# A change to a kernel

A Trainium2 kernel in raw Bass. Each change is traced through the code before it is run; then its result is given, and at the end why.

## The inputs

From the reference program:

~~~python
kernel_name = 'mk_perceiver_d2_seqx_r8_75a08e'
~~~

The reference program's inputs, by name, type and shape:

~~~text
x: float32 [8, 32, 256]
ctx_2048: float32 [8, 512, 256]
mask_BxS2_bk0: bool [8, 512]
L0_xattn_ln_w: float32 [256]
L0_xattn_ln_b: float32 [256]
L0_xattn_wq: float32 [2048, 256]
L0_xattn_wq_scale: float32 []
L0_xattn_q_in_scale: float32 [256]
L0_xattn_wqx: float32 [2048, 256]
L0_xattn_wqx_scale: float32 []
L0_xattn_qx_in_scale: float32 [256]
L0_xattn_wk: float32 [1024, 256]
L0_xattn_wk_scale: float32 []
L0_xattn_k_in_scale: float32 [256]
L0_xattn_wv: float32 [1024, 256]
L0_xattn_wv_scale: float32 []
L0_xattn_v_in_scale: float32 [256]
L0_xattn_w_kv_x: float32 [2048, 256]
L0_xattn_qln_w: float32 [128]
L0_xattn_qln_b: float32 [128]
L0_xattn_kln_w: float32 [128]
L0_xattn_kln_b: float32 [128]
L0_xattn_qxln_w: float32 [128]
L0_xattn_qxln_b: float32 [128]
L0_xattn_kxln_w: float32 [128]
L0_xattn_kxln_b: float32 [128]
L0_xattn_wproj: float32 [256, 4096]
L0_xattn_proj_w_scale: float32 []
L0_xattn_proj_in_scale: float32 []
L0_xattn_proj_smooth: float32 [4096]
L0_attn_Wxproj: float32 [129, 256]
L0_attn_Winproj: float32 [64, 256]
L0_attn_Woutproj: float32 [256, 64]
L0_attn_conv_w: float32 [256, 1, 4]
L0_attn_conv_b: float32 [256]
L0_attn_A_log: float32 [64]
L0_attn_D: float32 [256]
L0_ffn_Wr: float32 [256, 8]
L0_ffn_Wg: float32 [8, 256, 256]
L0_ffn_Wu: float32 [8, 256, 256]
L0_ffn_Wd: float32 [8, 256, 256]
L1_attn_Wq: float32 [256, 256]
L1_attn_Wk: float32 [256, 64]
L1_attn_Wv: float32 [256, 64]
L1_attn_Wo: float32 [256, 256]
L1_ffn_lut: float32 [16]
L1_ffn_gate_idx: int32 [688, 256]
L1_ffn_up_idx: int32 [688, 256]
L1_ffn_down_idx: int32 [256, 688]
~~~

## The kernel

This version passes the check below. Parts that the changes do not touch are left out, as marked.

~~~python
from contextlib import ExitStack
import concourse.bass as bass
from concourse import mybir
fp32 = mybir.dt.float32
fp32r = mybir.dt.float32r
bf16 = mybir.dt.bfloat16
u16 = mybir.dt.uint16
u8 = mybir.dt.uint8
i32 = mybir.dt.int32
ALU = mybir.AluOpType
ACT = mybir.ActivationFunctionType
AX = mybir.AxisListType.X
DS = bass.DynSlice
B, S, C, NK = 8, 32, 256, 512
T = B * S
TT, CT, KT = T // 128, C // 128, NK // 128
G, HPG, D = 8, 2, 128
NH = G * HPG
# ... lines 19 to 45 left out
WORDS = [
    ("consts", NCONST, FRONT, LATE), ("vec", NVEC, FRONT, LATE), ("small", 960, FRONT, LATE),
    ("x", TT * C, FRONT, LATE), ("A_first", NH * C, FRONT, TAIL),
    ("A_last", NH * C, FRONT, LOOP), ("ctxT_ring", 2 * CT * NK, FRONT, LAST), ("ctx_ring", 2 * KT * C, FRONT, LAST),
# ... lines 50 to 57 left out
    ("s", 2 * KT * NK, LOOP, LAST, "wch"), ("catx", NH * T, LOOP, LAST, "zu"),
    ("px", CT * NH * 64, LOOP, LAST, "catc"), ("qtmp", 1280, LOOP, LAST, "catc"),
    ("vecs", 5 * NK, LOOP, LAST, "raw"), ("ctx_hi1", CT * NK, LOOP, LAST, "raw"),
    ("keys", B * KT * C, TAIL, LATE, "catc"),
# ... lines 62 to 97 left out
def build(nc, io, out):
    ctx = ExitStack()
    with ctx:
# ... lines 101 to 128 left out
        def bank(n, *dims):
            v = PS[:, n * 512:(n + 1) * 512]
            if len(dims) == 2:
                return v[:, 0:dims[0] * dims[1]].rearrange("p (a b) -> p a b", a=dims[0])
            if len(dims) == 3:
                return v[:, 0:dims[0] * dims[1] * dims[2]].rearrange("p (a b c) -> p a b c", a=dims[0], b=dims[1])
            return v
# ... lines 136 to 154 left out
        ssq, krs0, krs = small(2, KT, G), small(KT, G), small(2, KT, G)
        kvar, knt, eps = small(KT, G), small(KT, G), small(1)
        mcol, mbeta, mshift, offset = small(4), small(4), small(4), small(B, 4)
        lut_gap = small(LUTN // 2)
        pscale = small(1)
# ... lines 160 to 180 left out
        catc_ready = sem("catc_ready")
        wpc_hi_ready, wpc_split = sem("wpc_hi_ready"), sem("wpc_split")
# ... lines 183 to 193 left out
        core_full, core_added = sem("core_full"), sem("core_added")
# ... lines 195 to 203 left out
        bits_ready, lut_leaf, lut_term = (sem(n) for n in ("bits_ready", "lut_leaf", "lut_term"))
# ... lines 205 to 235 left out
        def act_rstd(act, step, n, k, src=None, scale=1.0):
# ... lines 237 to 243 left out
        def round_fp8(step, n, dst):
# ... lines 245 to 248 left out
            return nc.vector.tensor_tensor(dst, y_bf[:, 0:n], m_bf[:, 0:n], ALU.subtract)
# ... lines 250 to 253 left out
        wpc = buf("zu", NH, C)
# ... lines 255 to 264 left out
        wpc_hi, wpc_lo = buf("lutw", NH, C, dtype=fp32r), buf("zu", NH, C, dtype=fp32r)
# ... lines 266 to 269 left out
        keysr = [buf("ctx_ring", KT, C), buf("ctx_ring", KT, C, skip=KT * C)]
        sS = [buf("s", KT, NK), buf("s", KT, NK, skip=KT * NK)]
# ... lines 272 to 280 left out
        wpx = buf("A_first", NH, C)
        wpx_lo, wpx_hi = buf("A_first", NH, C, dtype=fp32r), buf("beta", NH, C, dtype=fp32r)
        betaT = buf("qfront", 4, T)
        wk_hi, wk_lo = buf("wkc", CT, G * D, dtype=fp32r), buf("wkT", CT, G * D, dtype=fp32r)
        ctx_hi = [buf("ctx_hi0", CT, NK, dtype=fp32r), buf("ctx_hi1", CT, NK, dtype=fp32r)]
        ctx_lo = [buf("ctxT_ring", CT, NK, skip=k * CT * NK, dtype=fp32r) for k in range(2)]
        A_hi = buf("A_hi", CT, NK, dtype=fp32r)
        A_lo = buf("A", B, CT, NH * S, dtype=fp32r)
        SCALE = D ** -0.5
        def score_bank(b, t, *dims):
            return bank((2, 3, 2, 3)[t] if isinstance(b, int) and b == 0 else (2, 3, 7, 2)[t], *dims)
        busy = consts[:, 0:256].bitcast(bf16)
        def keep_clock(n, nb):
# ... lines 294 to 301 stand in the diff
                if prev:
                    mix(b - 1, 1 - k, 1)
                    total(b - 1)
                spread(b)
                if pair is not None:
                    values(pair, 0)
                    values(pair, 1)
                if late_pair is not None:
                    keys(b + 1, 1 - k, range(2))
                    values(late_pair, 0)
                    values(late_pair, 1)
                    keys(b + 1, 1 - k, range(2, KT))
                elif more:
                    keys(b + 1, 1 - k)
            def scores(b, k, tiles=range(KT)):
                pe.wait_ge(ctx_split, b + 1)
                pe.wait_ge(A_split, b + 1)
                if not (isinstance(b, int) and b < 2):
                    pe.wait_ge(sum_read, b - 1)
                for t in tiles:
                    if t == 1 and isinstance(b, int) and b == 0:
                        pe.wait_ge(low_read, 1)
                    elif t == 1 and isinstance(b, int) and b == B - 1:
# ... lines 325 to 332 stand in the diff
                    elif t == 3:
                        pe.wait_ge(scaled, 4 * b + 1)
                    lo = A_lo[:, b, :, :] if isinstance(b, int) else A_lo[:, DS(b, 1), :, :].rearrange(
                        "p o c m -> p (o c) m")
                    product(score_bank(b, t), k, t, A_hi, lo).then_inc(st_full, 1)
            def keys(b, k, tiles=range(KT)):
                pe.wait_ge(ctx_split, b + 1)
                for t in tiles:
                    n = 4 * b + t
                    for hf in range(2):
                        if not (isinstance(b, int) and n == 0):
                            pe.wait_ge(sq_ready, 2 * n + hf - 1)
                        last = product(bank(hf), k, t, wk_hi[:, :, hf * 512:hf * 512 + 512],
                                       wk_lo[:, :, hf * 512:hf * 512 + 512])
                        last.then_inc(kx_full, 1)
# ... lines 348 to 354 left out
            def maxima(b):
                pe.wait_ge(mxf_ready, b + 1)
                if not (isinstance(b, int) and b == 0):
                    pe.wait_ge(shifted, b)
                for j in range(4):
                    last = nc.tensor.transpose(bank(4, 4, 128)[:, j, :], mx[:, j * 128:j * 128 + 128], ident)
                last.then_inc(tr_full, 1)
            def spread(b):
                pe.wait_ge(m_ready, b + 1)
                for j in range(4):
                    last = nc.tensor.transpose(bank(4, 4, 128)[:, j, :], mshift[:, j:j + 1].broadcast_to([128, 128]), ident)
                last.then_inc(mb_full, 1)
            def mix(b, k, c):
                if c == 0:
                    pe.wait_ge(p_ready, b + 1)
# ... lines 370 to 375 stand in the diff
                last.then_inc(pctx, 1)
            def total(b):
                pe.wait_ge(psum_ready, b + 1)
# ... lines 379 to 388 stand in the diff
                            cat = catc[:, i, j * 128:j * 128 + 128]
                            nc.tensor.matmul(o[:, j, :], cat, wpc_hi[:, i, :], start=i == 0 and j == 0, stop=False,
                                             skip_group_check=True)
                            last = nc.tensor.matmul(o[:, j, :], cat, wpc_lo[:, i, :], start=False, stop=i == NH - 1,
                                                    skip_group_check=True)
                if i == NH - 1:
                    last.then_inc(core_full, 1)
            def project_out(j, heads, after):
                pe.wait_ge(catx_ready, after)
                for i in heads:
                    if j == 0 and i % 4 == 0:
                        pe.wait_ge(wpx_split, i // 4 + 1)
# ... lines 401 to 405 left out
            def values(p, hf):
# ... lines 407 to 409 left out
                else:
                    pe.wait_ge(scaled, 28 if isinstance(p, int) and p == 2 else 8 * p + 16)
# ... lines 412 to 420 left out
            keys(0, 0, range(1))
            scores_core(4)
            keys(0, 0, range(1, 2))
            mix_core(3)
            keys(0, 0, range(2, 3))
            scores(0, 0, range(1))
            mix_core(4)
            keys(0, 0, range(3, KT))
            scores(0, 0, range(1, 2))
            keys(1, 1, range(1))
            scores(0, 0, range(2, KT))
            project_core((0,))
# ... lines 433 to 443 stand in the diff
            def values_of(k, nb, groups):
                for g in groups:
                    for c in range(CT):
                        last = nc.tensor.matmul(bank(nb)[:, g * 64:(g + 1) * 64], wvT[:, c, g * D:(g + 1) * D],
                                                px[:, c, 2 * g:2 * g + 2, k * S:(k + 1) * S],
                                                start=c == 0, stop=c == CT - 1)
                last.then_inc(v_full, 1)
            step(6, 0, late_pair=2)
            step(7, 1, more=False)
            pe.wait_ge(sq_ready, 8 * B)
            project_out(0, range(NH), 4)
            mix(7, 1, 0)
# ... lines 456 to 469 left out
        def loop_act(act, self_step, read_queries, core_exponentials, smooth):
# ... lines 471 to 473 left out
            def squares(b, k, t):
                n = 4 * b + t
                if t == 0 and not (isinstance(b, int) and b < 2):
                    act.wait_ge(krs_ready, b - 1)
                for hf in range(2):
                    act.wait_ge(kx_full, 2 * n + hf + 1)
                    if not (isinstance(b, int) and n == 0):
                        act.wait_ge(sq_ready, 2 * n + hf - 1)
                    for g in range(4):
                        last = nc.scalar.activation(sq[:, (4 * hf + g) * D:(4 * hf + g + 1) * D],
                                                    bank(hf)[:, g * D:(g + 1) * D], ACT.Square,
                                                    accum_out=ssq[:, k, t, 4 * hf + g:4 * hf + g + 1])
                    last.then_inc(sq_ready, 1)
            def key_rstd(b, k):
                act.wait_ge(sq_ready, 8 * b + 8)
                if not (isinstance(b, int) and b == 0):
                    act.wait_ge(krs_ready, b)
# ... lines 491 to 496 stand in the diff
                    for m in range(3):
                        leaf(act, b - 1, m)
                if prev:
                    inverse(b - 1)
# ... lines 501 to 507 stand in the diff
            def exponentials(b, k):
                act.wait_ge(shifted, b + 1)
                nc.scalar.activation(sS[k], sS[k], ACT.Exp, scale=SCALE).then_inc(p_ready, 1)
            def inverse(b):
                act.wait_ge(sum_full, b + 1)
                self_step(nc.scalar.activation(R, bank(2), ACT.Ln))
                nc.scalar.activation(R, R, ACT.Exp, scale=-1.0).then_inc(r_ready, 1)
            read_queries()
            core_exponentials(0)
            squares(0, 0, 0)
            squares(0, 0, 1)
            core_exponentials(1)
            smooth(0)
            squares(0, 0, 2)
            split_context(1, 1)
            squares(0, 0, 3)
            key_rstd(0, 0)
            smooth(1)
            step(0, 0, prev=False)
# ... lines 527 to 537 left out
            step(7, 1, more=False, next_context=False)
# ... lines 539 to 541 left out
        def leaf(act, k, m):
            if k == 0:
                act.wait_ge(bits_ready, m + 1)
            elif k == 1:
# ... lines 546 to 558 left out
        def loop_pool(pool, self_step):
# ... lines 560 to 564 left out
            for i in range(4):
                nc.gpsimd.tensor_copy(wpc_hi[:, 4 * i:4 * i + 4, :], wpc[:, 4 * i:4 * i + 4, :]).then_inc(wpc_hi_ready, 1)
# ... lines 567 to 570 left out
        def lo_of_A(dve, b):
            dve.wait_ge(A_hi_ready, b + 1)
            nc.vector.tensor_tensor(A_lo[:, b, :, :], A[:, b, :, :], A_hi, ALU.subtract).then_inc(A_split, 1)
        def lo_of_context(dve, b, k):
            dve.wait_ge(ctx_hi_ready, b + 1)
            nc.vector.tensor_tensor(ctx_lo[k], ctxT[k], ctx_hi[k], ALU.subtract).then_inc(ctx_split, 1)
        def low_bits(dve, self_step, m):
            dve.wait_ge(ld_idx[m], 16)
            self_step(nc.vector.tensor_scalar(low_bit[:, m, :].bitcast(u16), idx[:, m, :].bitcast(u16), 0x0101, None,
                                              ALU.bitwise_and))
        def even_part(m):
            packed = idx[:, m, :].bitcast(u16)
            nc.vector.tensor_scalar(packed, packed, 0xFEFE, None, ALU.bitwise_and).then_inc(bits_ready, 1)
        def loop_dve(dve, self_step, quantize_core):
            def score_tiles(b, k):
                for t in range(KT):
# ... lines 587 to 591 left out
                                            krs[:, k, t, :].unsqueeze(2).broadcast_to([128, G, 64]), ALU.mult)\
                        .then_inc(scaled, 1)
                    if t > 0:
                        dve.wait_ge(scaled, n + 1)
                        top = nc.vector.tensor_tensor(mx, sS[k][:, 0, :] if t == 1 else mx, sS[k][:, t, :], ALU.max)
                        if t < KT - 1:
                            self_step(top)
                        else:
                            top.then_inc(mxf_ready, 1)
            def split_weights():
                for i in range(4):
                    dve.wait_ge(wpx_hi_ready, i + 1)
                    nc.vector.tensor_tensor(wpx_lo[:, 4 * i:4 * i + 4, :], wpx[:, 4 * i:4 * i + 4, :],
# ... lines 605 to 613 stand in the diff
                if pair is not None:
                    read_values(pair, 0)
                    quantize_values(pair, 0)
                if next_context:
                    lo_of_context(dve, b + 2, k)
                if b == 4:
                    split_weights()
                term(dve, b - 1, 1)
                if pair is not None:
                    read_values(pair, 1)
                    quantize_values(pair, 1)
                term(dve, b - 1, 2)
                if late_pair is not None:
                    for hf in range(2):
# ... lines 628 to 658 stand in the diff
                dve.wait_ge(beta_turned, 1)
            def key_scale(b, k):
                dve.wait_ge(sq_ready, 8 * b + 8)
                self_step(nc.vector.tensor_scalar(kvar, ssq[:, k], 1.0 / D, EPS, ALU.mult, ALU.add))
                dve.wait_ge(krstd_ready, b + 1)
                self_step(nc.vector.tensor_tensor(knt, krs0, krs0, ALU.mult))
                self_step(nc.vector.scalar_tensor_tensor(knt, knt, -0.5, kvar, ALU.mult, ALU.mult))
                nc.vector.scalar_tensor_tensor(krs[:, k], knt, 1.5, krs0, ALU.add, ALU.mult).then_inc(krs_ready, 1)
                dve.wait_ge(krs_ready, b + 1)
            def sums(b, k):
                dve.wait_ge(p_ready, b + 1)
                if not (isinstance(b, int) and b == 0):
                    dve.wait_ge(sum_full, b)
                self_step(nc.vector.tensor_tensor(ps2, sS[k][:, 0:2, :], sS[k][:, 2:4, :], ALU.add))
                nc.vector.tensor_tensor(ps2[:, 0, :], ps2[:, 0, :], ps2[:, 1, :], ALU.add).then_inc(psum_ready, 1)
            def maxima(b):
# ... lines 675 to 677 left out
                nc.vector.tensor_tensor(mshift, mbeta, offset[:, b, :], ALU.subtract).then_inc(m_ready, 1)
            def shift(b, k):
                dve.wait_ge(mb_full, b + 1)
                nc.vector.tensor_tensor(sS[k], sS[k], bank(4).unsqueeze(1).broadcast_to([128, KT, 512]), ALU.subtract)\
                    .then_inc(shifted, 1)
            def normalise(b, k):
# ... lines 684 to 688 left out
                if k == 0 and not (isinstance(b, int) and b == 0):
# ... lines 690 to 700 left out
                                        .broadcast_to([128, 8, 64]), ALU.mult).then_inc(v_read, 1)
            def quantize_values(p, hf):
                heads = slice(8 * hf, 8 * hf + 8)
                dve.wait_ge(v_read, 2 * p + hf + 2)
                self_step(nc.vector.tensor_scalar(y_q, y_q, FP8_MAX, -FP8_MAX, ALU.min, ALU.max))
                dst = catx[:, heads, DS(2 * S * p, 2 * S)]
                self_step(nc.vector.tensor_scalar(e_q.bitcast(u16), y_q.bitcast(u16), 0x7F80,
                                                  None, ALU.bitwise_and))
                self_step(nc.vector.tensor_scalar(m_q, e_q, FP8_MIN_NORMAL, ROUND, ALU.max,
                                                  ALU.mult))
                self_step(nc.vector.tensor_tensor(y_q, y_q, m_q, ALU.add))
                nc.vector.tensor_tensor(dst, y_q.rearrange("p (a q) -> p a q", a=8),
                                        m_q.rearrange("p (a q) -> p a q", a=8), ALU.subtract)\
# ... lines 714 to 720 stand in the diff
            step(4, 0)
            step(5, 1, pair=1)
            step(6, 0, next_context=False, late_pair=2)
            score_tiles(7, 1)
            sums(6, 0)
            maxima(7)
            shift(7, 1)
            normalise(6, 0)
            sums(7, 1)
            dve.wait_ge(core_added, 1)
            def quantize_heads(b, nb, heads):
                dve.wait_ge(catx_ready, 6 if b == 6 else 7 + heads.start // 8)
                n = heads.stop - heads.start
# ... lines 734 to 741 left out
                nc.vector.tensor_tensor(catx[:, heads, b * S:(b + 1) * S], y.rearrange("p (a q) -> p a q", a=n),
                                        m.rearrange("p (a q) -> p a q", a=n), ALU.subtract).then_inc(catx_ready, 1)
# ... lines 744 to 759 left out
            for hf in range(2):
                dve.wait_ge(v_full, 8 + hf)
                quantize_heads(7, 7 if hf else 3, slice(8 * hf, 8 * hf + 8))
                if hf == 0:
                    dve.wait_ge(proj_out, 1)
                    nc.vector.scalar_tensor_tensor(x[:, 0, :], bank(0)[:, 0:C], pscale, x[:, 0, :], ALU.mult,
# ... lines 766 to 768 left out
        keysT_all, keys_all = buf("keysT", CT, B, NK), buf("keys", B, KT, C)
# ... lines 770 to 796 left out
        pT = buf("probs", TT, KT * 128, skip=TT * NK)
# ... lines 798 to 814 left out
        ld_w = {n: sem("ld_" + n) for n in ("ssm", "keysT", "keys", "mask", "rot")}
# ... lines 816 to 822 left out
        mask_ready, sc_full, sc_shift, sc_exp, pt_full, pt_ready, read_full = (sem(n) for n in (
            "mask_ready", "sc_full", "sc_shift", "sc_exp", "pt_full", "pt_ready", "read_full"))
        qkv_full, rot_ready, v_ready, rsc_full, rsc_shift, rsc_exp, rp_ready, rmix_full, oT_ready, wo_full = (
            sem(n) for n in ("qkv_full", "rot_ready", "v_ready", "rsc_full", "rsc_shift", "rsc_exp", "rp_ready",
                             "rmix_full", "oT_ready", "wo_full"))
        ffn_full, ffn_silu, ffn_ready, ffn_out, stored = (sem(n) for n in (
            "ffn_full", "ffn_silu", "ffn_ready", "ffn_out", "stored"))
        oT_ready_act, pt_ready_act = sem("oT_ready_act"), sem("pt_ready_act")
        XC = {"proj": 1, "ssm": 2, "moe": 3, "read": 5, "rot": 7, "ffn": 9}
        ITEMS = [(e, (0, 1)) for e in range(NE - 2)] + [(e, (j,)) for j in range(TT) for e in (NE - 2, NE - 1)]
        def tokens(halves):
            return slice(128 * halves[0], 128 * halves[-1] + 128)
        def same_place(n):
# ... lines 836 to 842 stand in the diff
        FFN_PARTS = ((0, 4), (4, 6))
        def tail_sync(sp):
            sp.wait_ge(st_full, 28)
            sp.dma_start(w_ssm, io["ssm_in"]).then_inc(ld_w["ssm"], 16)
            sp.dma_start(w_ssmo, io["ssm_out"]).then_inc(ld_w["ssm"], 16)
            sp.dma_start(wr, io["router"]).then_inc(ld_w["ssm"], 16)
            sp.wait_ge(kx_full, 64)
            for e in range(4):
                sp.dma_start(wgu[e], io["gate_up"][e]).then_inc(ld_e[e], 16)
            sp.wait_ge(st_full, 32)
            sp.dma_start(wdn, io["down"]).then_inc(ld_down, 16)
            sp.wait_ge(loop_over, 3)
# ... lines 855 to 861 left out
            for b in range(4):
                sp.dma_start(keys_all[:, b, :, :], io["ctx"][b]).then_inc(ld_w["keys"], 16)
            for e in range(4, NE):
                sp.wait_ge(gu_full, 2 * (e - 4) + 2)
                sp.dma_start(wgu[e - 4], io["gate_up"][e]).then_inc(ld_e[e - 4], 16)
                sp.dma_start(keys_all[:, e, :, :], io["ctx"][e]).then_inc(ld_w["keys"], 16)
# ... lines 868 to 876 left out
        def tail_pe(pe):
            def turn_half(k, j):
                pe.wait_ge(ln_done, 2 * k + j)
                for c in range(CT):
                    last = nc.tensor.transpose(bank(TURNED[k, j], CT, 128)[:, c, :], h[:, j, c * 128:c * 128 + 128], ident)
                last.then_inc(turned, 1)
            turn_half(1, 0)
            keep_clock(8, 7)
# ... lines 885 to 910 left out
            keep_clock(11, 6)
# ... lines 912 to 979 left out
            def turn_probs(j):
                pe.wait_ge(sc_exp, j + 1)
                for t in range(KT):
                    last = nc.tensor.transpose(bank(PROBED[j], KT, 128)[:, t, :], pr[:, j, t * 128:t * 128 + 128], ident)
                last.then_inc(pt_full, 1)
            def read_mix(j):
                pe.wait_ge(pt_ready_act, j + 1)
                for t in range(KT):
                    for b in range(4 * j, 4 * j + 4):
                        q0 = 32 * (b % 4)
                        last = nc.tensor.matmul(bank(READ[j])[q0:q0 + 32, 0:C], pT[:, j, t * 128 + q0:t * 128 + q0 + 32],
                                                keys_all[:, b, t, :], start=t == 0, stop=t == KT - 1,
# ... lines 992 to 999 left out
            pe.wait_ge(ld_w["keys"], 16 * B)
# ... lines 1001 to 1032 left out
            def rotary_mix(j):
                rpv = rs_.rearrange("p (j g h a) q -> p g j a h q", g=4, j=TT, h=2)
                pe.wait_ge(v_ready, TT)
# ... lines 1036 to 1041 left out
                                                    vr[q0:q0 + 32, j, 128 * a + 32 * g:128 * a + 32 * g + 32],
                                                    rpv[q0:q0 + 32, g, j, a], start=a == 0, stop=a == 1)
                last.then_inc(rmix_full, 1)
            def rotary_out(j):
                pe.wait_ge(oT_ready_act, j + 1)
                for h2 in range(2):
                    last = nc.tensor.matmul(bank(PROJECTED[j])[:, 0:C], oT[:, h2, j * 128:j * 128 + 128], wo_r[:, h2, :],
                                            start=h2 == 0, stop=h2 == 1)
                last.then_inc(wo_full, 1)
            turn_half(4, 0)
            pe.wait_ge(sc_shift, 2)
            pe.wait_ge(ld_w["rot"], 64)
            rotary_inputs(0)
# ... lines 1055 to 1061 stand in the diff
            turn_half(5, 0)
            def ffn_in(j, p, m):
                t = slice(128 * j, 128 * j + 128)
                i0, i1 = FFN_PARTS[p]
                o = bank(HIDDEN[j][2 * p + m], 4, 128)
                for i in range(i0, i1):
                    for c in range(CT):
                        w0 = c * IPAD + i * 128
                        last = nc.tensor.matmul(o[:, i - i0, :], lutw[:, m, w0:w0 + 128], hT[:, c, t],
                                                start=c == 0, stop=c == CT - 1)
                last.then_inc(ffn_full, 1)
            def ffn_down(j, p):
                i0, i1 = FFN_PARTS[p]
                pe.wait_ge(ffn_ready, 2 * j + p + 1)
                for i in range(i0, i1):
                    last = nc.tensor.matmul(bank(SUMMED[j])[:, 0:C], hm[:, i, j * 128:j * 128 + 128],
                                            lutw[:, 2, i * C:(i + 1) * C], start=i == 0, stop=i == IT - 1,
# ... lines 1079 to 1084 stand in the diff
            pe.wait_ge(hT_ready, 8)
            ffn_in(0, 0, 0)
            rotary_out(1)
            ffn_in(0, 0, 1)
            ffn_in(0, 1, 0)
            ffn_in(0, 1, 1)
            pe.wait_ge(lut_added[2], 16 * (LUTN // 2 - 1))
            ffn_down(0, 0)
            turn_half(5, 1)
            ffn_down(0, 1)
            pe.wait_ge(hT_ready, 9)
            ffn_in(1, 0, 0)
            ffn_in(1, 0, 1)
# ... lines 1098 to 1101 left out
        def tail_act(act, step):
# ... lines 1103 to 1160 left out
            def copy_values(j):
                act.wait_ge(qkv_full, 3 * j + 3)
                nc.scalar.activation(vr[:, j, :], bank(VALUED[j])[:, 0:256], ACT.Copy).then_inc(v_ready, 1)
# ... lines 1164 to 1209 left out
        def tail_dve(dve, step):
            def norm():
                dve.wait_ge(x_ready, XC["ssm"])
                stats(dve, step, TT, [x[:, j, :] for j in range(TT)], 8)
                for j in range(TT):
                    nc.vector.tensor_scalar(h[:, j, :], x[:, j, :], mv[:, j, 0:1], rs[:, j:j + 1],
                                            ALU.subtract, ALU.mult).then_inc(ln_done, 1)
# ... lines 1217 to 1221 left out
            def first_normal(j):
                dve.wait_ge(ln_rstd, 7 + j)
                newton(dve, step, rs[:, j:j + 1], rs0[:, j:j + 1], var[:, j:j + 1], nt[:, j:j + 1])
                nc.vector.tensor_scalar(h[:, j, :], x[:, j, :], mv[:, j, 0:1], rs[:, j:j + 1], ALU.subtract, ALU.mult)\
                    .then_inc(ln_done, 1)
            def pad_half(j):
                dve.wait_ge(turned, j + 1)
                return nc.vector.tensor_copy(hpad[:, :, 4 * j:4 * j + 4, 3:S + 3], bank(TURNED[1, j], CT, 4, S))
            def read_turned(j):
                dve.wait_ge(turned, 3 + j)
                nc.vector.tensor_copy(hT[:, :, j * 128:j * 128 + 128], bank(TURNED[2, j], CT, 128)).then_inc(hT_ready, 1)
# ... lines 1233 to 1237 left out
            nc.vector.scalar_tensor_tensor(x[:, 1, :], bank(1)[:, 0:C], pscale, x[:, 1, :], ALU.mult, ALU.add)\
# ... lines 1239 to 1271 left out
            def lo_of_experts(e):
                dve.wait_ge(gu_hi_ready, e + 1)
                nc.vector.tensor_tensor(wgu_lo[e % 4], wgu[e % 4], wgu_hi[e % 2], ALU.subtract).then_inc(gu_split, 1)
# ... lines 1275 to 1280 left out
            for j in range(TT):
                t = slice(128 * j, 128 * j + 128)
                dve.wait_ge(hT_hi_ready, 1 + j)
                nc.vector.tensor_tensor(hT_lo[:, :, t], hT[:, :, t], hT_hi[:, :, t], ALU.subtract).then_inc(hT_split, 1)
# ... lines 1285 to 1292 left out
            def route_best(k):
# ... lines 1294 to 1300 left out
                else:
                    nc.vector.tensor_tensor(gate2[:, 1, :], top[:, 1, :], top[:, 0, :], ALU.subtract).then_inc(gap_ready, 1)
# ... lines 1303 to 1333 left out
            def half_normal(k, j):
                dve.wait_ge(ln_rstd, 2 * k + 4 + j)
                newton(dve, step, rs[:, j:j + 1], rs0[:, j:j + 1], var[:, j:j + 1], nt[:, j:j + 1])
                nc.vector.tensor_scalar(h[:, j, :], x[:, j, :], mv[:, j, 0:1], rs[:, j:j + 1], ALU.subtract, ALU.mult)\
                    .then_inc(ln_done, 1)
            def read_half(k, j):
                dve.wait_ge(turned, 2 * k - 1 + j)
                nc.vector.tensor_copy(hT[:, :, 128 * j:128 * j + 128], bank(TURNED[k, j], CT, 128)).then_inc(hT_ready, 1)
# ... lines 1342 to 1411 left out
            def rotate_queries(j):
                t = slice(128 * j, 128 * j + 128)
                mixed = const("mixed").unsqueeze(1).unsqueeze(1).broadcast_to([128, 4, 4, S])
                dve.wait_ge(qkv_full, 3 * j + 2)
                nc.vector.tensor_tensor(qr[:, :, t].rearrange("p a (b s) -> p a b s", b=4), bank(ASKED[j], 4, 4, S),
                                        mixed, ALU.mult).then_inc(rot_ready, 1)
            def rotary_shift(j):
# ... lines 1419 to 1423 left out
                nc.vector.tensor_tensor(rs_[:, m, :], rs_[:, m, :], amax[:, m].unsqueeze(2).broadcast_to([128, 16, 32]),
                                        ALU.subtract).then_inc(rsc_shift, 1)
# ... lines 1426 to 1432 left out
                step(nc.vector.tensor_tensor(rp_[:, m, :], rs_[:, m, :], asum[:, m].unsqueeze(2)
                                             .broadcast_to([128, 16, 32]), ALU.mult))
                nc.vector.transpose(rs_[:, m, :], rp_[:, m, :]).then_inc(rp_ready, 1)
            def add_rotary(j):
                dve.wait_ge(wo_full, j + 1)
                nc.vector.tensor_tensor(x[:, j, :], x[:, j, :], bank(PROJECTED[j])[:, 0:C], ALU.add).then_inc(x_ready, 1)
            def ffn_products(j, p):
                t = slice(128 * j, 128 * j + 128)
                i0, i1 = FFN_PARTS[p]
                dve.wait_ge(ffn_silu, 2 * j + p + 1)
                dve.wait_ge(ffn_full, 4 * j + 2 * p + 2)
                nc.vector.tensor_tensor(hm[:, i0:i1, t], sgf[:, i0:i1, t],
# ... lines 1445 to 1452 stand in the diff
            rotate_queries(1)
            rotary_weights(0)
            rotary_shift(1)
            add_rotary(0)
            half_stats(5, 0)
            rotary_sums(1)
            half_normal(5, 0)
            rotary_weights(1)
            read_half(5, 0)
            add_rotary(1)
# ... lines 1463 to 1470 stand in the diff
                dve.wait_ge(ffn_out, j + 1)
                nc.vector.tensor_tensor(x[:, j, :], x[:, j, :], bank(SUMMED[j])[:, 0:C], ALU.add).then_inc(x_ready, 1)
        block = ctx.enter_context(nc.Block())
        @block.sync
        def _(sp):
            sp.dma_start(x, io["x"]).then_inc(ld_x, 16)
            sp.dma_start(vec, io["vectors"]).then_inc(ld_vec, 16)
            sp.dma_start(consts, io["consts"]).then_inc(ld_const, 16)
            sp.dma_start(wkn, io["wk_nat"]).then_inc(ld_wkn, 16)
            sp.dma_start(wch[0], io["chunks"][0]).then_inc(ld_chunk[0], 16)
            sp.dma_start(wch[1], io["chunks"][1]).then_inc(ld_chunk[1], 16)
            sp.dma_start(wkT, io["wkT"]).then_inc(ld_wkT, 16)
# ... lines 1483 to 1491 left out
            sp.dma_start(wpc, io["wproj"][:, 0:NH, :]).then_inc(ld_wpc, 16)
# ... lines 1493 to 1511 left out
        def _(pe):
# ... lines 1513 to 1528 left out
            keep_clock(3, 0)
            def project(n, quarters=range(4)):
                pe.wait_ge(xs_ready, SCALED.index(VARIANT[n]) + 1)
                pe.wait_ge(ld_chunk[n % 2], 16 * (n // 2 + 1))
                for q in quarters:
# ... lines 1534 to 1538 left out
                    elif n:
# ... lines 1540 to 1734 left out
        def _(dve):
# ... lines 1736 to 1748 left out
            for j in range(TT):
                last = nc.vector.tensor_scalar(h0[:, j, :], x[:, j, :], mv[:, j, 0:1], rs[:, j:j + 1],
                                               ALU.subtract, ALU.mult)
# ... lines 1752 to 1783 left out
            def center_key_weights():
                nc.vector.tensor_tensor(key_heads, key_heads, key_means.unsqueeze(2).broadcast_to([128, CT * G, D]),
                                        ALU.subtract).then_inc(wk_centered, 1)
# ... lines 1787 to 1805 left out
            def head_variances(n):
                k = ZORDER.index(n)
                step(nc.vector.tensor_tensor(mv[:, :, 0], st[:, :, 1], st[:, :, 4], ALU.add))
                step(nc.vector.tensor_tensor(mv[:, :, 1], st[:, :, 1], st[:, :, 4], ALU.subtract))
# ... lines 1810 to 1835 left out
            step(nc.vector.tensor_tensor(lut_gap, table[:, :, 1], table[:, :, 0], ALU.subtract))
            step(nc.vector.tensor_tensor(pscale, col("proj_w_scale"), col("proj_in_scale"), ALU.mult))
            nc.vector.tensor_copy(bk, col("kxln_b").broadcast_to([128, 32])).then_inc(bk_ready, 1)
            dve.wait_ge(lnT_kept, 1)
            scaled_input(1, lnT)
            head_stats(0, range(1))
            key_weight_means()
            head_stats(0, range(1, 2))
            head_variances(0)
            scale_heads(0)
            head_stats(1)
            head_variances(1)
            read_chunk(2, range(2))
            scale_heads(1)
            read_chunk(2, range(2, 4))
            scaled_input(3, lnT)
# ... lines 1852 to 1869 stand in the diff
                if low:
                    dve.wait_ge(low_full, 1)
                    nc.vector.transpose(at_s[low].rearrange("p a q -> p (a q)"), bank(3)).then_inc(low_read, 1)
                    dve.wait_ge(low_read, 1)
                else:
                    dve.wait_ge(ring_full, RING_AT["scores3"] + 1)
                    nc.vector.transpose(at_s[low].rearrange("p a q -> p (a q)"), bank(4 + RING_AT["scores3"] % 4))\
                        .then_inc(ring_read["dve"], 1)
                    dve.wait_ge(ring_read["dve"], reads("dve", RING_AT["scores3"] + 1))
                step(nc.vector.tensor_reduce(amax[:, 0:16], at_s[low], AX, ALU.max))
                nc.vector.tensor_tensor(at_s[low], at_s[low], amax[:, 0:16].unsqueeze(2).broadcast_to([128, 16, 32]),
                                        ALU.subtract).then_inc(shifted_core, 1)
            def core_weights(low):
                dve.wait_ge(exp_core, low + 1)
                step(nc.vector.tensor_reduce(asum[:, 0:16], at_p[low], AX, ALU.add))
                step(nc.vector.reciprocal(asum[:, 0:16], asum[:, 0:16]))
                step(nc.vector.tensor_tensor(at_p[low], at_p[low], asum[:, 0:16].unsqueeze(2)
                                             .broadcast_to([128, 16, 32]), ALU.mult))
                nc.vector.transpose(at_s[low].rearrange("p a q -> p (a q)"), at_p[low].rearrange("p a q -> p (a q)"))\
                    .then_inc(weights_core, 1)
            def quantize_core(n):
                dve.wait_ge(y_core, n + 1)
                if n:
                    dve.wait_ge(catc_ready, n)
                y4 = y_all[n // 2][:, 4 * (n % 2):4 * (n % 2) + 4, :].rearrange("p a t -> p (a t)")
                step(nc.vector.tensor_scalar(y_bf, y4, FP8_MAX, -FP8_MAX, ALU.min, ALU.max))
# ... lines 1896 to 1907 stand in the diff
def kernel(**inputs):
    import numpy as np
    import concourse.bacc as bacc
    from concourse.bass_utils import run_bass_kernel_spmd
    a = {k: np.asarray(v) for k, v in inputs.items()}
    f32 = np.float32
    def tiles(w):
        return w.reshape(-1, 128, w.shape[-1]).transpose(1, 0, 2)
    def column(v, n):
        return np.asarray(v).reshape(n, 128).T
    X, M = "L0_xattn_", "L0_attn_"
    cols = [column(a[X + "ln_w"], CT), column(a[X + "ln_b"], CT)]
# ... lines 1920 to 1960 left out
    arrays = {
# ... lines 1962 to 1965 left out
        "ctxT": ctx.reshape(B, NK, CT, 128).transpose(0, 3, 2, 1), "ctx": ctx.reshape(B, KT, 128, C).transpose(0, 2, 1, 3),
# ... lines 1967 to 1985 left out
~~~

## The check

Each version is built for the chip and then run in the instruction-level simulator with its race detector on. The run must end, and the outputs must be finite and agree with the reference within bounds. A version can fail by a data race, a semaphore race, a deadlock, NaN or inf, wrong values, a read of memory that it has not written, or a refusal by the build. The simulator fills memory that was never written with NaN and refuses most reads of bytes that still belong to an earlier tile.

## Change 1, to the kernel above

~~~diff
--- before.py
+++ after.py
@@ -294,8 +294,9 @@
             for _ in range(n):
                 nc.tensor.matmul(bank(nb), busy[:, 0:128], busy, start=True, stop=True)
         def loop_pe(pe, turn, mix_core, scores_core):
-            def step(b, k, pair=None, prev=True, more=True, late_pair=None):
-                scores(b, k)
+            def step(b, k, pair=None, prev=True, more=True, late_pair=None, scored=False):
+                if not scored:
+                    scores(b, k)
                 if prev:
                     mix(b - 1, 1 - k, 0)
                 maxima(b)
@@ -325,8 +326,6 @@
                         pe.wait_ge(v_read, B - 1)
                     elif t == 1 and k == 0:
                         pe.wait_ge(v_read, b - 1)
-                    if t == 2 and isinstance(b, int) and b == 1:
-                        pe.wait_ge(core_added, 1)
                     if isinstance(b, int) and b == 0:
                         if t > 1:
                             pe.wait_ge(scaled, t - 1)
@@ -370,6 +369,8 @@
                     pe.wait_ge(ld_ctx[k], 8 * (b - k) + 16)
                     if not (isinstance(b, int) and b == 0):
                         pe.wait_ge(px_ready, 2 * b)
+                elif isinstance(b, int) and b == 0:
+                    pe.wait_ge(core_added, 1)
                 for t in range(KT):
                     last = nc.tensor.matmul(bank(5 + c), keysr[k][:, t, c * 128:c * 128 + 128], sS[k][:, t, :],
                                             start=t == 0, stop=t == KT - 1)
@@ -379,10 +380,10 @@
                 pe.wait_ge(scaled, 4 * KT * 2 - 1 if isinstance(b, int) and b == B - 1 else 4 * b + 7)
                 nc.tensor.matmul(bank(2), ones, ps2[:, 0, :], start=True, stop=True).then_inc(sum_full, 1)
             def project_core(parts):
-                pe.wait_ge(wpc_split, 4)
                 pe.wait_ge(ring_read["act"], reads("act", RING_AT["mix4"] + 4))
-                o = bank(7, TT, C)
+                o = bank(6, TT, C)
                 for part in parts:
+                    pe.wait_ge(wpc_split, part + 1)
                     pe.wait_ge(catc_ready, part + 1)
                     for i in range(4 * part, 4 * part + 4):
                         for j in range(TT):
@@ -433,11 +434,15 @@
             maxima(0)
             keys(1, 1, range(1, 2))
             spread(0)
+            keys(1, 1, range(2, 3))
             project_core((1,))
-            keys(1, 1, range(2, KT))
-            project_core((2, 3))
+            keys(1, 1, range(3, KT))
+            project_core((2,))
             pe.wait_ge(ld_wvT, 16)
-            step(1, 1)
+            scores(1, 1, range(2))
+            project_core((3,))
+            scores(1, 1, range(2, KT))
+            step(1, 1, scored=True)
             with pe.Fori(1, 3) as i:
                 step(2 * i, 0)
                 step(2 * i + 1, 1, pair=i - 1)
@@ -491,6 +496,8 @@
                 self_step(nc.scalar.activation(krs0, ssq[:, k], ACT.Ln, scale=1.0 / D, bias=eps))
                 nc.scalar.activation(krs0, krs0, ACT.Exp, scale=-0.5).then_inc(krstd_ready, 1)
             def step(b, k, prev=True, more=True, next_context=True):
+                if b == 0:
+                    squares(1, 1, 0)
                 if more:
                     split_A(act, b + 1)
                 if b:
@@ -501,7 +508,7 @@
                 if next_context:
                     split_context(b + 2, k)
                 if more:
-                    for t in range(KT):
+                    for t in range(1 if b == 0 else 0, KT):
                         squares(b + 1, 1 - k, t)
                     key_rstd(b + 1, 1 - k)
                 exponentials(b, k)
@@ -605,9 +612,16 @@
                                             wpx_hi[:, 4 * i:4 * i + 4, :], ALU.subtract).then_inc(wpx_split, 1)
             def step(b, k, pair=None, next_context=True, late_pair=None):
                 score_tiles(b, k)
+                if b == 1:
+                    add_core()
+                    lo_of_context(dve, 2, 0)
                 lo_of_A(dve, b + 1)
                 sums(b - 1, 1 - k)
                 maxima(b)
+                if b == 1:
+                    low_bits(dve, self_step, 2)
+                    even_part(2)
+                    dve.wait_ge(bits_ready, 3)
                 term(dve, b - 1, 0)
                 shift(b, k)
                 normalise(b - 1, 1 - k)
@@ -628,31 +642,32 @@
                         read_values(late_pair, hf)
                         quantize_values(late_pair, hf)
                 key_scale(b + 1, 1 - k)
-            def low_of_core_weights(parts):
-                for i in parts:
-                    dve.wait_ge(wpc_hi_ready, i + 1)
-                    nc.vector.tensor_tensor(wpc_lo[:, 4 * i:4 * i + 4, :], wpc[:, 4 * i:4 * i + 4, :],
-                                            wpc_hi[:, 4 * i:4 * i + 4, :], ALU.subtract).then_inc(wpc_split, 1)
+            def low_of_core_weights(i):
+                dve.wait_ge(wpc_hi_ready, i + 1)
+                nc.vector.tensor_tensor(wpc_lo[:, 4 * i:4 * i + 4, :], wpc[:, 4 * i:4 * i + 4, :],
+                                        wpc_hi[:, 4 * i:4 * i + 4, :], ALU.subtract).then_inc(wpc_split, 1)
             def first_step():
                 quantize_core(0)
-                low_of_core_weights(range(2))
+                low_of_core_weights(0)
                 lo_of_context(dve, 1, 1)
-                low_of_core_weights(range(2, 4))
+                low_of_core_weights(1)
                 key_scale(0, 0)
                 score_tiles(0, 0)
-                quantize_core(1)
                 turn_beta()
                 maxima(0)
+                low_of_core_weights(2)
+                quantize_core(1)
+                quantize_core(2)
+                low_of_core_weights(3)
+                lo_of_A(dve, 1)
+                quantize_core(3)
                 shift(0, 0)
-                quantize_core(2)
-                quantize_core(3)
-                lo_of_A(dve, 1)
-                lo_of_context(dve, 2, 0)
                 key_scale(1, 1)
+            def add_core():
                 dve.wait_ge(core_full, 1)
-                nc.vector.scalar_tensor_tensor(x, bank(7, TT, C), pscale, x, ALU.mult, ALU.add).then_inc(core_added, 1)
+                nc.vector.scalar_tensor_tensor(x, bank(6, TT, C), pscale, x, ALU.mult, ALU.add).then_inc(core_added, 1)
             def turn_beta():
-                dve.wait_ge(catc_ready, 2)
+                dve.wait_ge(catc_ready, 1)
                 self_step(nc.vector.transpose(betaT.rearrange("p j t -> p (j t)"), beta.rearrange("p j t -> p (j t)")))
                 nc.vector.tensor_copy(offset, betaT.rearrange("p j (b s) -> p b j s", b=B)[:, :, :, 0])\
                     .then_inc(beta_turned, 1)
@@ -714,7 +729,6 @@
                     .then_inc(catx_ready, 1)
             nc.vector.memset(nt[:, 29:30], 0.0).then_inc(v_read, 1)
             first_step()
-            dve.wait_ge(bits_ready, 3)
             step(1, 1)
             step(2, 0)
             step(3, 1, pair=0)
@@ -836,7 +850,7 @@
             return n - 2 if n < 8 else n - 4
         def gate_bank(n):
             return {8: 6, 9: 0}.get(n, 2 * (n % 2))
-        TURNED = {(1, 0): 5, (1, 1): 6, (2, 0): 6, (2, 1): 3, (3, 0): 2, (3, 1): 3, (4, 0): 4, (4, 1): 5, (5, 0): 1, (5, 1): 1}
+        TURNED = {(1, 0): 5, (1, 1): 6, (2, 0): 6, (2, 1): 3, (3, 0): 2, (3, 1): 3, (4, 0): 4, (4, 1): 3, (5, 0): 1, (5, 1): 1}
         SCORED, PROBED, READ, KEYED, ASKED, VALUED = (6, 7), (0, 1), (2, 3), (6, 1), (7, 2), (0, 3)
         MIXED, PROJECTED = ((0, 1, 2, 3), (4, 5, 6, 7)), (0, 4)
         HIDDEN, SUMMED = ((2, 3, 6, 7), (0, 4, 2, 3)), (5, 6)
@@ -1055,7 +1069,10 @@
             turn_half(4, 1)
             rotary_scores(0)
             rotary_inputs(1)
+            pe.wait_ge(v_ready, 1)
+            keep_clock(3, 0)
             rotary_scores(1)
+            keep_clock(3, 0)
             rotary_mix(0)
             rotary_out(0)
             keep_clock(8, 2)
@@ -1079,6 +1096,7 @@
                                             skip_group_check=True)
                 if p == 1:
                     last.then_inc(ffn_out, 1)
+            keep_clock(3, 0)
             rotary_mix(1)
             for m in range(2):
                 pe.wait_ge(lut_added[m], 16 * (LUTN // 2 - 1))
@@ -1445,8 +1463,8 @@
                                         bank(HIDDEN[j][2 * p + 1], 4, 128)[:, 0:i1 - i0, :], ALU.mult)\
                     .then_inc(ffn_ready, 1)
             rotate_keys(0)
+            rotate_queries(0)
             read_half(4, 1)
-            rotate_queries(0)
             rotary_shift(0)
             rotate_keys(1)
             rotary_sums(0)
@@ -1463,8 +1481,8 @@
             half_stats(5, 1)
             ffn_products(0, 0)
             half_normal(5, 1)
+            ffn_products(0, 1)
             read_half(5, 1)
-            ffn_products(0, 1)
             ffn_products(1, 0)
             ffn_products(1, 1)
             for j in range(TT):
@@ -1852,18 +1870,19 @@
             center_key_weights()
             head_stats(2)
             head_variances(2)
+            low_bits(dve, step, 0)
             scale_heads(2)
             scaled_input(2, lnT)
             head_stats(3)
             head_variances(3)
-            low_bits(dve, step, 0)
+            even_part(0)
             scale_heads(3)
             dve.wait_ge(wk_hi_ready, 1)
             nc.vector.tensor_tensor(wk_lo, wkT, wk_hi, ALU.subtract).then_inc(wk_split, 1)
             lo_of_context(dve, 0, 0)
             head_stats(4)
             head_variances(4)
-            even_part(0)
+            low_bits(dve, step, 1)
             scale_heads(4)
             read_chunk(5, range(2, 4))
             def core_scores(low):
@@ -1896,12 +1915,9 @@
                 round_fp8(step, 4 * T, catc_flat[n]).then_inc(catc_ready, 1)
             core_scores(0)
             lo_of_A(dve, 0)
-            low_bits(dve, step, 1)
+            even_part(1)
             core_weights(0)
             core_scores(1)
-            even_part(1)
-            low_bits(dve, step, 2)
-            even_part(2)
             core_weights(1)
             loop_dve(dve, step, quantize_core)
             tail_dve(dve, step)
~~~

### Trace

1. Hunks in order.
 - PE `step`: gains `scored`, which skips `scores`.
 - `scores`: the `core_added` wait at b=1, t=2 (bank 7) goes.
 - `mix`: c=1, b=0 now waits `core_added`.
 - `project_core`: bank 7 becomes bank 6; `wpc_split` is waited per part.
 - PE prologue: `keys(1,1,·)`, project parts and `scores(1,1,·)` interleave.
 - ACT `step(0)`: `squares(1,1,0)` goes first.
 - DVE `step(1)`: gains `add_core`, `lo_of_context(2,0)`, `low_bits(2)`, `even_part(2)` and the `bits_ready` wait.
 - `first_step`: reordered; `turn_beta` waits `catc_ready` 1.
 - Tail: `TURNED[4,1]` 5 to 3, three `keep_clock(3, 0)`, a `v_ready` wait, `rotate_queries(0)` and `ffn_products(0,1)` earlier.
 - Front DVE: `low_bits` and `even_part` move.

2. Bank 6 before `project_core`. Ring banks are `4 + RING_AT[..] % 4`. The wait `reads("act", RING_AT["mix4"] + 4)` stands before every part. If mix4 takes four consecutive slots, as the +4 indicates, it covers banks 4 to 7, bank 6 included. The definition of `reads` is left out.

3. Bank 6 afterwards. `mix` writes `bank(5 + c)`, so c=1 hits bank 6. The first is `mix(0, 0, 1)` in `step(1, 1)`; b-1 is the int 0, so the `elif` fires and waits `core_added` 1, attached to the DVE read of bank 6. Between the parts PE writes banks 0/1 (keys), 2/3 (scores t=0,1) and 4 (maxima, spread). The Trainium skill says a first matmul clears written-bits over its own bank only, so the open sum in bank 6 survives.

4. Bank 7 at `scores(1,1)` t=2: `(2,3,7,2)[2]` is 7. The core sum no longer lives there and the ring wait of step 2 precedes it on PE. Banks 2 and 3 for t=0,1: last read by `score_tiles(0,0)` t=2,3; PE passed `mxf_ready` 1 in `maxima(0)`, which follows `dve.wait_ge(scaled, n + 1)` for n=3. Closed. t=3 waits `scaled` 5.

5. Does the PE prologue deadlock? `project_core((0,))` needs `wpc_split` 1 and `catc_ready` 1, the first two items of `first_step`. `maxima(0)` needs `mxf_ready` 1 from `score_tiles(0,0)`, whose four score tiles are issued earlier. `keys(1,1,1)` waits `sq_ready` 9 and 10, given by `squares(1,1,0)`, now first in ACT `step(0)`; its `kx_full` 9, 10 come from `keys(1,1,0)`. `spread(0)` needs `m_ready` 1: DVE `turn_beta`, `maxima(0)`. Then `keys(1,1,2)` waits 11 and 12: `squares(1,1,1)`, behind `split_A(1)` and `split_context(2,0)`. In the earlier order those two also had to finish before `keys(1,1,1)` and `spread(0)`, hence before `shift(0,0)`, so they could not depend on anything DVE issued from there on.

6. DVE continues: `low_of_core_weights(2)`, `quantize_core(1)`, `(2)`, weights 3, `lo_of_A(1)` (`A_hi_ready` 2 from `split_A(1)`), `quantize_core(3)`, `shift(0,0)` (`mb_full` 1), `key_scale(1,1)` (`sq_ready` 16 after `keys(1,1,3)`). PE meanwhile needs `wpc_split` 2, 3 and `catc_ready` 2, 3, all before anything DVE awaits from a later PE point. `keys(1,1,3)` sits behind `project_core((1,))` only. `scores(1,1,range(2))` needs `A_split` 2 and `ctx_split` 2; both come. `project_core((3,))` needs 4 and 4; both come. No cycle.

7. DVE `step(1,1)`: tiles t=0,1 have `st_full` 5, 6; t=2,3 follow `project_core((3,))`. `add_core` then waits `core_full` 1, already issued ahead of t=2. `lo_of_context(2,0)` waits `ctx_hi_ready` 3 from ACT `step(0)`. `lo_of_A(2)` needs `split_A(2)`, the first item of ACT `step(1)`. `sums(0,0)` needs `p_ready` 1. `maxima(1)` needs `tr_full` 2; PE before it runs only `mix(0,0,0)`, which has `p_ready` 1. `shift(1,1)` needs `spread(1)`, after `mix(0,0,1)` (`core_added` met) and `total(0)` (`psum_ready` 1 met).

8. Could the late `even_part(2)` stall ACT? `leaf(act, 0, m)` waits `bits_ready` m+1, up to 3. DVE reaches `even_part(2)` after items needing ACT only up to `split_A(2)`, which stands before the leaves. `term(0,0)` follows. Closed. Increment order stays 0, 1, 2, and each `low_bits(m)` is a `step` before its in-place `even_part(m)`. The idx loads that feed the moved `low_bits(0)` and `(1)` are left out.

9. Overlays: `px` and `qtmp` lie on `catc`. The first `px` writer, `normalise(0, 0)`, comes after `add_core`, which waits `core_full`; all reads of catc are over. `catx` on `zu` is first written at pair 0, in step 3. `wpc_hi` on `lutw`: `term(0,0)` is after `add_core`. Whether `leaf` touches lutw is left out; ACT's `split_A(2)` must overwrite `A_hi` after `scores(1)`, whose last tiles follow part 3 on PE.

10. `betaT` lies on `qfront`. If that also holds the rounding temporaries, `quantize_core(0)` must be done before the transpose: `catc_ready` 1 says so. `quantize_core(1)` must not overwrite betaT early: `dve.wait_ge(beta_turned, 1)` ends `turn_beta`. `beta` is not written by `quantize_core`, and `score_tiles(0,0)` now lies between; its writer is left out.

11. ACT `squares(1,1,0)`: writes `ssq[:, 1, 0]` and `sq`; it keeps its `sq_ready` 7 and 8 waits. The later loop starts at t=1, so no tile repeats or is missed. `low_of_core_weights` increments `wpc_split` in order 0..3.

12. Tail bank 3. `turn_half(4,1)` waits `ln_done` 9; that normalisation reads x half 1 after the read result in `READ[1]` = 3 was added. The next writer is `VALUED[1]` = 3 in `rotary_inputs(1)`, which must read hT half 1, so it follows `read_half(4,1)`. `rotary_inputs(0)` uses 6, 7, 0. `rotary_scores(0)`'s banks are left out; with `rotate_queries(0)` now ahead of `read_half(4,1)`, they must not include 3.

13. `keep_clock(3, 0)`. First: bank 0 held `VALUED[0]`; `v_ready` 1 sits on ACT's copy of it. `copy_values(0)` needs `qkv_full` 3, issued before. Its place in ACT's order is left out. Second: same bank, PE only, before `rotary_mix(0)` restarts it. Third: bank 0 held `PROJECTED[0]`; `turn_half(5, 0)` waits `ln_done` 10, which follows `add_rotary(0)`. Closed. The operands are the same `busy` view.

14. `rotate_queries(0)` needs `qkv_full` 2, issued before `turn_half(4,1)`. `ffn_products(0,1)` needs `ffn_full` 4, issued before `ffn_down(0,0)`; `turn_half(5,1)` needs only `half_normal(5,1)`, still ahead. No cycle.

15. Weighing: no fault is established. The riskiest new access is the core sum in bank 6, closed by `pe.wait_ge(core_added, 1)` in `mix` and the ring wait. What remains are left-out lines, among them rotary score banks, the place of `copy_values(0)`, idx loads. The forecast is a pass, with a race as the likeliest alternative.

Verdict before the run: it passes the check (chance of passing: 80 in 100).

### Result

The version passed the check. It also gave the right result on a Trainium2 chip.

## Why change 1 passed

A near version deadlocked:

~~~text
DeadlockException: Deadlock detected!
simulate(): machine quiescent with 24 timeline(s) still parked — deadlock:
  core 0 I-2537: parked on SemWait { wait: SyncWait { sync_type: semaphore, id: 165, ant_name: Some("st_full"), wait_mode: sem_ge_imm, wait_value: Some(8), wait_reg: None }, receive_overhead_ns: 8 }
  core 0 I-3140: parked on SemWait { wait: SyncWait { sync_type: semaphore, id: 185, ant_name: Some("lut_term"), wait_mode: sem_ge_imm, wait_value: Some(4), wait_reg: None }, receive_overhead_ns: 8 }
[cut]
~~~

From that version to this one:

~~~diff
--- before.py
+++ after.py
@@ -622,4 +622,5 @@
                     low_bits(dve, self_step, 2)
                     even_part(2)
+                    dve.wait_ge(bits_ready, 3)
                 term(dve, b - 1, 0)
                 shift(b, k)
@@ -729,5 +730,4 @@
             nc.vector.memset(nt[:, 29:30], 0.0).then_inc(v_read, 1)
             first_step()
-            dve.wait_ge(bits_ready, 3)
             step(1, 1)
             step(2, 0)
~~~

The easiest place to break was the third `bits_ready` increment. The change moves `even_part(2)` from before `loop_dve` into `step(1, 1)`, and `even_part` is the printed line that raises `bits_ready`. Calls 0 and 1 give 2. The wait for 3, if DVE keeps it, must therefore move behind call 2; here `dve.wait_ge(bits_ready, 3)` directly follows `even_part(2)` and orders the in-place rewrite before `term(dve, b - 1, 0)`.

The near version kept that wait between `first_step()` and `step(1, 1)`. DVE then waited for an increment that only its own later instruction makes. The rule comes from the code: one queue cannot pass a wait met only by its own later work.

The printed message does not name DVE's wait, since it is cut. It fits, though. With DVE stopped, the first tile of `step(1, 1)` is never scaled and `scaled` stays at 4. PE's t=3 score for b=1 needs `4 * b + 1` = 5, so `st_full` reaches 7 and the wait for 8 starves. That waiter is likely `split_A` for b=2, whose body is left out. The `lut_term` 4 wait is likely a further consequence, as no `term` runs.

In the kernel before the change the early wait was safe, because all three `even_part` calls preceded `loop_dve`.

The trace in hindsight. The forecast was right. Step 8 came closest to the deciding point: it found that `even_part(2)` needs ACT only up to `split_A(2)` and that the increments stay in order. It never asked whether DVE itself waits for 3 beforehand, and step 1 omits the removal of `dve.wait_ge(bits_ready, 3)` after `first_step()`; step 7 simply goes on into `step(1,1)`.

The counts in steps 5, 6, 7, 11, 12 and 14 recompute correctly. Steps 2, 8, 9, 10, 12 and 13 lean on left-out lines: `reads`, the idx loads, `leaf`, the `qfront` users, the rotary score banks and the place of `copy_values(0)`. The pass shows none of these failed in the check; the chip run gave the right result separately.

To carry over. When a change moves an increment later on an engine's queue, list every wait on that semaphore, the same engine's own waits included, and check that each wait for the new count comes after the moved instruction or on another queue that can wait for it.
